# First version of a hand-synchronised RWKV layer kernel (time mix, per-head state scan, channel mix) over groups of four sequences

A Trainium2 kernel in raw Bass, reviewed for correctness before it was run.

## The reference

~~~python
import numpy as np
import jax
import jax.numpy as jnp
def _softmax(x, axis=-1):
    return jax.nn.softmax(x, axis=axis)
def _gelu(x):
    return jax.nn.gelu(x, approximate=True)
def _silu(x):
    return jax.nn.silu(x)
def _sigmoid(x):
    return jax.nn.sigmoid(x)
def _layernorm(x, axis=-1, eps=1e-05):
    m = jnp.mean(x, axis=axis, keepdims=True)
    v = jnp.var(x, axis=axis, keepdims=True)
    return (x - m) / jnp.sqrt(v + eps)
def _scatter_add(tgt, idx, src, axis=0):
    return tgt.at[idx].add(src)
def _segment_sum(src, seg, n):
    return jax.ops.segment_sum(src, seg, n)
kernel_name = 'mk_xattn_seq_d1_seqx_r4_c247e5'
def setup_inputs(seed: int=0):
    np.random.seed(seed)
    _w = jnp.asarray
    def _rec_inputs():
        import jax
        import jax.numpy as jnp
        _rk = jax.random.key(seed)
        x = 7.22e-05 + 1 * jax.random.normal(jax.random.fold_in(_rk, 1), (64, 128, 512), jnp.float32)
        _lenS = 128 - jax.random.randint(jax.random.fold_in(_rk, 7), (64,), 0, max(1, 128 // 4) + 1, jnp.int32)
        _lenS2 = 128 - jax.random.randint(jax.random.fold_in(_rk, 8), (64,), 0, max(1, 128 // 4) + 1, jnp.int32)
        _ctx_2048P = jax.random.normal(jax.random.fold_in(_rk, 11), (64, 16, 512), jnp.float32)
        _ctx_2048c = jax.random.dirichlet(jax.random.fold_in(_rk, 511), 0.3 * jnp.ones((16,), jnp.float32), (64, 128))
        _ctx_2048t = jnp.einsum('bsk,bkd->bsd', _ctx_2048c, _ctx_2048P)
        _ctx_2048t = _ctx_2048t * jax.lax.rsqrt(jnp.mean(jnp.square(_ctx_2048t)) + 1e-12) * 0.953939
        ctx_2048 = 3.03215e-05 + 0.0999827 * (_ctx_2048t + 0.3 * jax.random.normal(jax.random.fold_in(_rk, 611), (64, 128, 512), jnp.float32))
        return (x, ctx_2048)
    x, ctx_2048 = _rec_inputs()
    def _L0_xattn_setup():
        import jax, jax.numpy as jnp
        import numpy as np
        N_HEAD = 32
        EPS = 1e-05
        def _ln(x, w, b):
            m = jnp.mean(x, axis=-1, keepdims=True)
            v = jnp.mean((x - m) ** 2, axis=-1, keepdims=True)
            return (x - m) * jax.lax.rsqrt(v + EPS) * w + b
        def _forward(x, state, i, ln1_w, ln1_b, ln2_w, ln2_b, maa_x, maa_w, maa_k, maa_v, maa_r, maa_g, maa_w1, maa_w2, time_decay, decay_w1, decay_w2, faaaa, Wr, Wk, Wv, Wg, Wo, gn_w, gn_b, fmaa_k, fmaa_r, fWk, fWr, fWv):
            B, L, C = x.shape
            H = N_HEAD
            S = C // H
            i0 = (2 + S) * i
            xa = _ln(x, ln1_w, ln1_b)
            sx = jnp.concatenate([state[:, i0 + 1][:, None], xa[:, :-1]], axis=1) - xa
            xxx = xa + sx * maa_x
            t = jnp.tanh(xxx @ maa_w1).reshape(B, L, 5, -1)
            m = jnp.einsum('blfd,fdc->blfc', t, maa_w2)
            mw, mk, mv, mr, mg = (m[:, :, j] for j in range(5))
            xw = xa + sx * (maa_w + mw)
            xk = xa + sx * (maa_k + mk)
            xv = xa + sx * (maa_v + mv)
            xr = xa + sx * (maa_r + mr)
            xg = xa + sx * (maa_g + mg)
            w = time_decay + jnp.tanh(xw @ decay_w1) @ decay_w2
            w = jnp.exp(-jnp.exp(w)).reshape(B, L, H, S)
            r = (xr @ Wr.T).reshape(B, L, H, S)
            k = (xk @ Wk.T).reshape(B, L, H, S)
            v = (xv @ Wv.T).reshape(B, L, H, S)
            g = jax.nn.silu(xg @ Wg.T)
            s0 = state[:, i0 + 2:i0 + 2 + S].reshape(B, H, S, S)
            def step(s, inp):
                k_l, v_l, w_l, r_l = inp
                a = k_l[..., :, None] * v_l[..., None, :]
                out = jnp.einsum('bhs,bhst->bht', r_l, faaaa * a + s)
                s_new = a + w_l[..., None] * s
                return (s_new, out)
            seq = tuple((z.transpose(1, 0, 2, 3) for z in (k, v, w, r)))
            _, outs = jax.lax.scan(step, s0, seq)
            y = outs.transpose(1, 0, 2, 3)
            gm = jnp.mean(y, axis=-1, keepdims=True)
            gv = jnp.mean((y - gm) ** 2, axis=-1, keepdims=True)
            y = ((y - gm) * jax.lax.rsqrt(gv + EPS)).reshape(B, L, C) * gn_w + gn_b
            x = x + y * g @ Wo.T
            xc = _ln(x, ln2_w, ln2_b)
            sxc = jnp.concatenate([state[:, i0][:, None], xc[:, :-1]], axis=1) - xc
            xk2 = xc + sxc * fmaa_k
            xr2 = xc + sxc * fmaa_r
            rr = jax.nn.sigmoid(xr2 @ fWr.T)
            kk = jnp.square(jax.nn.relu(xk2 @ fWk.T))
            x = x + rr * (kk @ fWv.T)
            return x
        key = jax.random.key(seed)
        B, L, C, H = (8, 128, 512, N_HEAD)
        S = C // H
        DM, DD = (32, 64)
        ks = jax.random.split(key, 32)
        n = lambda k, shp, s=1.0: jax.random.normal(k, shp, dtype=jnp.float32) * s
        u = lambda k, shp: jax.random.uniform(k, shp, dtype=jnp.float32)
        inp = {'x': n(ks[0], (B, L, C)), 'state': n(ks[1], (B, 2 + S, C), 0.1), 'i': 0, 'ln1_w': jnp.ones((C,), jnp.float32), 'ln1_b': jnp.zeros((C,), jnp.float32), 'ln2_w': jnp.ones((C,), jnp.float32), 'ln2_b': jnp.zeros((C,), jnp.float32), 'maa_x': u(ks[2], (C,)), 'maa_w': u(ks[3], (C,)), 'maa_k': u(ks[4], (C,)), 'maa_v': u(ks[5], (C,)), 'maa_r': u(ks[6], (C,)), 'maa_g': u(ks[7], (C,)), 'maa_w1': n(ks[8], (C, 5 * DM), 0.02), 'maa_w2': n(ks[9], (5, DM, C), 0.02), 'time_decay': n(ks[10], (C,), 0.5), 'decay_w1': n(ks[11], (C, DD), 0.02), 'decay_w2': n(ks[12], (DD, C), 0.02), 'faaaa': n(ks[13], (H, S, 1), 0.1), 'Wr': n(ks[14], (C, C), 0.02), 'Wk': n(ks[15], (C, C), 0.02), 'Wv': n(ks[16], (C, C), 0.02), 'Wg': n(ks[17], (C, C), 0.02), 'Wo': n(ks[18], (C, C), 0.02), 'gn_w': jnp.ones((C,), jnp.float32), 'gn_b': jnp.zeros((C,), jnp.float32), 'fmaa_k': u(ks[19], (C,)), 'fmaa_r': u(ks[20], (C,)), 'fWk': n(ks[21], (C, C), 0.02), 'fWr': n(ks[22], (C, C), 0.02), 'fWv': n(ks[23], (C, C), 0.02)}
        return inp
    _L0_xattn_all = _L0_xattn_setup()
    _L0_xattn_in = {k: v for k, v in _L0_xattn_all.items() if k in ('ln1_w', 'ln1_b', 'ln2_w', 'ln2_b', 'maa_x', 'maa_w', 'maa_k', 'maa_v', 'maa_r', 'maa_g', 'maa_w1', 'maa_w2', 'time_decay', 'decay_w1', 'decay_w2', 'faaaa', 'Wr', 'Wk', 'Wv', 'Wg', 'Wo', 'gn_w', 'gn_b', 'fmaa_k', 'fmaa_r', 'fWk', 'fWr', 'fWv')}
    del _L0_xattn_all
    return {'x': x, 'ctx_2048': ctx_2048, 'L0_xattn_ln1_w': _L0_xattn_in['ln1_w'], 'L0_xattn_ln1_b': _L0_xattn_in['ln1_b'], 'L0_xattn_ln2_w': _L0_xattn_in['ln2_w'], 'L0_xattn_ln2_b': _L0_xattn_in['ln2_b'], 'L0_xattn_maa_x': _L0_xattn_in['maa_x'], 'L0_xattn_maa_w': _L0_xattn_in['maa_w'], 'L0_xattn_maa_k': _L0_xattn_in['maa_k'], 'L0_xattn_maa_v': _L0_xattn_in['maa_v'], 'L0_xattn_maa_r': _L0_xattn_in['maa_r'], 'L0_xattn_maa_g': _L0_xattn_in['maa_g'], 'L0_xattn_maa_w1': _L0_xattn_in['maa_w1'], 'L0_xattn_maa_w2': _L0_xattn_in['maa_w2'], 'L0_xattn_time_decay': _L0_xattn_in['time_decay'], 'L0_xattn_decay_w1': _L0_xattn_in['decay_w1'], 'L0_xattn_decay_w2': _L0_xattn_in['decay_w2'], 'L0_xattn_faaaa': _L0_xattn_in['faaaa'], 'L0_xattn_Wr': _L0_xattn_in['Wr'], 'L0_xattn_Wk': _L0_xattn_in['Wk'], 'L0_xattn_Wv': _L0_xattn_in['Wv'], 'L0_xattn_Wg': _L0_xattn_in['Wg'], 'L0_xattn_Wo': _L0_xattn_in['Wo'], 'L0_xattn_gn_w': _L0_xattn_in['gn_w'], 'L0_xattn_gn_b': _L0_xattn_in['gn_b'], 'L0_xattn_fmaa_k': _L0_xattn_in['fmaa_k'], 'L0_xattn_fmaa_r': _L0_xattn_in['fmaa_r'], 'L0_xattn_fWk': _L0_xattn_in['fWk'], 'L0_xattn_fWr': _L0_xattn_in['fWr'], 'L0_xattn_fWv': _L0_xattn_in['fWv']}
def reference(x, ctx_2048, L0_xattn_ln1_w, L0_xattn_ln1_b, L0_xattn_ln2_w, L0_xattn_ln2_b, L0_xattn_maa_x, L0_xattn_maa_w, L0_xattn_maa_k, L0_xattn_maa_v, L0_xattn_maa_r, L0_xattn_maa_g, L0_xattn_maa_w1, L0_xattn_maa_w2, L0_xattn_time_decay, L0_xattn_decay_w1, L0_xattn_decay_w2, L0_xattn_faaaa, L0_xattn_Wr, L0_xattn_Wk, L0_xattn_Wv, L0_xattn_Wg, L0_xattn_Wo, L0_xattn_gn_w, L0_xattn_gn_b, L0_xattn_fmaa_k, L0_xattn_fmaa_r, L0_xattn_fWk, L0_xattn_fWr, L0_xattn_fWv):
    import jax
    import jax.numpy as jnp
    def _L0_xattn_ref(x, state, i, ln1_w, ln1_b, ln2_w, ln2_b, maa_x, maa_w, maa_k, maa_v, maa_r, maa_g, maa_w1, maa_w2, time_decay, decay_w1, decay_w2, faaaa, Wr, Wk, Wv, Wg, Wo, gn_w, gn_b, fmaa_k, fmaa_r, fWk, fWr, fWv):
        import jax, jax.numpy as jnp
        import numpy as np
        N_HEAD = 32
        EPS = 1e-05
        def _ln(x, w, b):
            m = jnp.mean(x, axis=-1, keepdims=True)
            v = jnp.mean((x - m) ** 2, axis=-1, keepdims=True)
            return (x - m) * jax.lax.rsqrt(v + EPS) * w + b
        def _forward(x, state, i, ln1_w, ln1_b, ln2_w, ln2_b, maa_x, maa_w, maa_k, maa_v, maa_r, maa_g, maa_w1, maa_w2, time_decay, decay_w1, decay_w2, faaaa, Wr, Wk, Wv, Wg, Wo, gn_w, gn_b, fmaa_k, fmaa_r, fWk, fWr, fWv):
            B, L, C = x.shape
            H = N_HEAD
            S = C // H
            i0 = (2 + S) * i
            xa = _ln(x, ln1_w, ln1_b)
            sx = jnp.concatenate([state[:, i0 + 1][:, None], xa[:, :-1]], axis=1) - xa
            xxx = xa + sx * maa_x
            t = jnp.tanh(xxx @ maa_w1).reshape(B, L, 5, -1)
            m = jnp.einsum('blfd,fdc->blfc', t, maa_w2)
            mw, mk, mv, mr, mg = (m[:, :, j] for j in range(5))
            xw = xa + sx * (maa_w + mw)
            xk = xa + sx * (maa_k + mk)
            xv = xa + sx * (maa_v + mv)
            xr = xa + sx * (maa_r + mr)
            xg = xa + sx * (maa_g + mg)
            w = time_decay + jnp.tanh(xw @ decay_w1) @ decay_w2
            w = jnp.exp(-jnp.exp(w)).reshape(B, L, H, S)
            r = (xr @ Wr.T).reshape(B, L, H, S)
            k = (xk @ Wk.T).reshape(B, L, H, S)
            v = (xv @ Wv.T).reshape(B, L, H, S)
            g = jax.nn.silu(xg @ Wg.T)
            s0 = state[:, i0 + 2:i0 + 2 + S].reshape(B, H, S, S)
            def step(s, inp):
                k_l, v_l, w_l, r_l = inp
                a = k_l[..., :, None] * v_l[..., None, :]
                out = jnp.einsum('bhs,bhst->bht', r_l, faaaa * a + s)
                s_new = a + w_l[..., None] * s
                return (s_new, out)
            seq = tuple((z.transpose(1, 0, 2, 3) for z in (k, v, w, r)))
            _, outs = jax.lax.scan(step, s0, seq)
            y = outs.transpose(1, 0, 2, 3)
            gm = jnp.mean(y, axis=-1, keepdims=True)
            gv = jnp.mean((y - gm) ** 2, axis=-1, keepdims=True)
            y = ((y - gm) * jax.lax.rsqrt(gv + EPS)).reshape(B, L, C) * gn_w + gn_b
            x = x + y * g @ Wo.T
            xc = _ln(x, ln2_w, ln2_b)
            sxc = jnp.concatenate([state[:, i0][:, None], xc[:, :-1]], axis=1) - xc
            xk2 = xc + sxc * fmaa_k
            xr2 = xc + sxc * fmaa_r
            rr = jax.nn.sigmoid(xr2 @ fWr.T)
            kk = jnp.square(jax.nn.relu(xk2 @ fWk.T))
            x = x + rr * (kk @ fWv.T)
            return x
        return _forward(x, state, i, ln1_w, ln1_b, ln2_w, ln2_b, maa_x, maa_w, maa_k, maa_v, maa_r, maa_g, maa_w1, maa_w2, time_decay, decay_w1, decay_w2, faaaa, Wr, Wk, Wv, Wg, Wo, gn_w, gn_b, fmaa_k, fmaa_r, fWk, fWr, fWv)
    x = _L0_xattn_ref(x, ctx_2048, 0, L0_xattn_ln1_w, L0_xattn_ln1_b, L0_xattn_ln2_w, L0_xattn_ln2_b, L0_xattn_maa_x, L0_xattn_maa_w, L0_xattn_maa_k, L0_xattn_maa_v, L0_xattn_maa_r, L0_xattn_maa_g, L0_xattn_maa_w1, L0_xattn_maa_w2, L0_xattn_time_decay, L0_xattn_decay_w1, L0_xattn_decay_w2, L0_xattn_faaaa, L0_xattn_Wr, L0_xattn_Wk, L0_xattn_Wv, L0_xattn_Wg, L0_xattn_Wo, L0_xattn_gn_w, L0_xattn_gn_b, L0_xattn_fmaa_k, L0_xattn_fmaa_r, L0_xattn_fWk, L0_xattn_fWr, L0_xattn_fWv)
    return x
_drawn_inputs = setup_inputs
def setup_inputs(seed=0):
    import zlib
    import numpy as np
    out = dict(_drawn_inputs(seed))
    spreads = {'L0_xattn_ln1_w': (1.0, 0.2),
     'L0_xattn_ln1_b': (0.0, 0.1),
     'L0_xattn_ln2_w': (1.0, 0.6),
     'L0_xattn_ln2_b': (0.0, 0.8),
     'L0_xattn_gn_w': (1.0, 0.6),
     'L0_xattn_gn_b': (0.0, 0.8)}
    factors = {'ctx_2048': 17.369,
     'L0_xattn_maa_x': 6.585,
     'L0_xattn_maa_w': 8.0,
     'L0_xattn_maa_w1': 3.419,
     'L0_xattn_maa_w2': 3.423,
     'L0_xattn_decay_w1': 8.0,
     'L0_xattn_decay_w2': 8.0,
     'L0_xattn_faaaa': 3.672,
     'L0_xattn_fmaa_r': 8.0,
     'L0_xattn_fWr': 7.513}
    for name, (base, spread) in spreads.items():
        noise = np.random.default_rng([zlib.crc32(name.encode()), seed]).standard_normal(out[name].shape)
        drawn = base * np.exp(spread * noise) if base else spread * noise
        out[name] = jnp.asarray(drawn.astype(out[name].dtype))
    for name, factor in factors.items():
        out[name] = (out[name] * factor).astype(out[name].dtype)
    return out
~~~

## The kernel

A first version; none has passed the check yet.

The kernel runs the whole layer on one core, four sequences per trip for 16 trips, with one instruction stream per engine and monotonic counters that grow with the trip number. Projections and mixes rotate through three general PSUM banks. The recurrence becomes 64 scans per trip: TensorE broadcasts shifted v into one of four banks, ScalarE drops the initial state into column 0, and VectorE multiplies by shifted k and scans with the shifted decay. GpSimd then multiplies by r, and TensorE sums over each head. Value-side channels are permuted on the host so that one 32-row slice holds four state columns, and many buffers are aliased so that everything stays in SBUF.

~~~python
from contextlib import ExitStack
import concourse.bass as bass
from concourse import mybir
F32 = mybir.dt.float32
ALU = mybir.AluOpType
ACT = mybir.ActivationFunctionType
P = 128
GB = 4
T = GB * P
CT = 4
C = CT * P
S = 16
HT = P // S
DM, DD = 32, 64
EPS = 1e-5
NF = 5
BANKS = 3
STEPS = CT * S
RING = 4
VECS = ["ln1_w", "ln1_b", "ln2_w", "ln2_b", "maa_x", "maa_w", "maa_k", "maa_v", "maa_r", "maa_g",
        "time_decay", "faaaa", "gn_w", "gn_b", "fmaa_k", "fmaa_r"]
MATS = ["Wr", "Wk", "Wv", "Wg", "Wo", "fWk", "fWr", "fWv"]
SELS = ["ident", "spread", "gather", "headsum", "center", "headmean"]
SELW = {"ident": P, "spread": 4 * P, "gather": 4 * 32, "headsum": P, "center": P, "headmean": P}
def general_uses():
    uses = [("state", "act")] + [(f"tr1_{c}", "act") for c in range(CT)] + [("lora0", "act"), ("lora1", "act")]
    def mix(f):
        return [(f"mix{f}_{c}", "dve") for c in range(CT)]
    def proj(f):
        return [(f"proj{f}_{c}", "act") for c in range(CT)]
    uses += mix(0) + mix(1) + [("decay_in", "act")] + proj(0) + mix(2) + proj(1) + mix(3) + proj(2)
    uses += mix(4) + proj(3) + proj(4)
    for c in range(CT):
        uses += [(f"bonus_{c}", "dve"), (f"center_{c}", "dve"), (f"var_{c}", "act")]
    uses += [(f"wo_{b}", "dve") for b in range(GB)] + [(f"tr2_{c}", "act") for c in range(CT)]
    uses += [(f"key_{c}", "act") for c in range(CT)]
    for b in range(GB):
        uses += [(f"recept_{b}", "act"), (f"value_{b}", "dve")]
    return uses
def rwkv_kernel(nc, x, ctx_in, vecs, mats, maa_w1, maa_w2, decay_w1, decay_w2, sels, out):
    NB = x.shape[0]
    NG = NB // GB
    uses = general_uses()
    order = {name: n for n, (name, _) in enumerate(uses)}
    who = dict(uses)
    rank = {name: sum(w == who[name] for _, w in uses[:n]) for name, n in order.items()}
    per = {w: sum(u[1] == w for u in uses) for w in ("act", "dve")}
    with ExitStack() as ctx:
        def sb(name, shape):
            return ctx.enter_context(nc.sbuf_tensor(name, shape, F32))
        def sem(name):
            return ctx.enter_context(nc.semaphore(name))
        vec = sb("vec", [P, len(VECS), CT])
        mat = {n: sb("m_" + n, [P, CT, C]) for n in MATS}
        w1 = sb("w1", [P, CT, NF * DM])
        w2a = sb("w2a", [4 * DM, C])
        w2b = sb("w2b", [DM, C])
        dw1 = sb("dw1", [P, CT, DD])
        dw2 = sb("dw2", [DD, C])
        sel = {n: sb("s_" + n, [P, SELW[n]]) for n in SELS}
        eps = sb("eps", [P, 1])
        x_in = sb("x_in", [P, GB, C])
        x_res = sb("x_res", [P, GB, C])
        st_rows = sb("st_rows", [2 * GB, C])
        st_cols = sb("st_cols", [P, CT, 2, GB])
        s0 = sb("s0", [P, GB, CT, S])
        stats = sb("stats", [P, GB, 6])
        mv = sb("mv", [P, GB, 2])
        lnv = sb("lnv", [P, GB])
        rstd = sb("rstd", [P, GB])
        xa = sb("xa", [P, CT, GB, P + 1])
        sx = sb("sx", [P, CT, T])
        xz = [sb(f"xz{i}", [P, CT, T]) for i in range(2)]
        th0 = sb("th0", [4 * DM, T])
        th1 = sb("th1", [DM, T])
        dl = sb("dl", [DD, T])
        ew = sb("ew", [P, 2, T])
        w_sh = sb("w_sh", [P, CT, GB, P])
        k_pad = sb("k_pad", [P, CT, GB, P + 1])
        v_pad = sb("v_pad", [P, CT, GB, P + 1])
        r_sb = sb("r_sb", [P, CT, GB, P])
        g_sb = sb("g_sb", [P, CT, T])
        xn = g_sb[:, :, :]
        states = sb("states", [P, RING, GB, P])
        mixt = states[:, :, :, :].rearrange("p r b l -> p r (b l)")
        rr = mixt
        prods = sb("prods", [P, RING, T])
        rkf = sb("rkf", [P, GB, P])
        bon = sb("bon", [P, GB, P])
        y_sb = sb("y_sb", [P, T])
        ysq = sb("ysq", [P, T])
        lnr = ew[:, 0, :]
        rs = sb("rs", [P, T])
        z_sb = ysq
        yg = xz[1]
        x1 = x_res
        relu = ew
        kk = sx
        xk2, xr2 = xz
        bank = [ctx.enter_context(nc.psum_tensor(f"gen{i}", [P, T], F32)) for i in range(BANKS)]
        vb = [ctx.enter_context(nc.psum_tensor(f"vb{i}", [P, GB, P], F32)) for i in range(RING)]
        y_ps = ctx.enter_context(nc.psum_tensor("y_ps", [P, T], F32))
        const_in, x_landed, st_landed, s0_landed, res_landed, stored = (
            sem(n) for n in ("const_in", "x_landed", "st_landed", "s0_landed", "res_landed", "stored"))
        preset = sem("preset")
        filled = sem("filled")
        act_drained = sem("act_drained")
        dve_drained = sem("dve_drained")
        stat = sem("stat")
        lnv_done = sem("lnv_done")
        rstd_done = sem("rstd_done")
        normed = sem("normed")
        shifted = sem("shifted")
        mixed_x = sem("mixed_x")
        mixed = sem("mixed")
        edge = sem("edge")
        decay_ready = sem("decay_ready")
        bcast, s0_put, kv, scanned, prodded, summed = (
            sem(n) for n in ("bcast", "s0_put", "kv", "scanned", "prodded", "summed"))
        bonus_in = sem("bonus_in")
        y_done = sem("y_done")
        squared = sem("squared")
        rs_ready = sem("rs_ready")
        yg_ready = sem("yg_ready")
        shifted2 = sem("shifted2")
        mixed2 = sem("mixed2")
        key_ready = sem("key_ready")
        gated = sem("gated")
        block = ctx.enter_context(nc.Block())
        def v_(name, c):
            return vec[:, VECS.index(name), c:c + 1]
        def at(g, count, n):
            return g * count + n
        def reuse(g, count, n, depth):
            return g * count + max(n + 1 - depth, 0)
        def fill_value(g, name):
            return at(g, len(uses), order[name] + 1)
        def wait_drained(eng, g, name):
            s, w = (act_drained, "act") if who[name] == "act" else (dve_drained, "dve")
            eng.wait_ge(s, at(g, per[w], rank[name] + 1))
        def gbank(name):
            return bank[order[name] % BANKS]
        shifted_view = [xa[:, c, :, 0:P] for c in range(CT)]
        token_view = [xa[:, c, :, 1:P + 1] for c in range(CT)]
        def b3(ap):
            return ap.rearrange("p (b l) -> p b l", b=GB)
        @block.sync
        def _(sp):
            n_const = [0]
            def const(dst, src):
                sp.dma_start(dst, src).then_inc(const_in, 16)
                n_const[0] += 1
            def load(g):
                sp.dma_start(x_in[:, :, :], x[bass.ds(g * GB, GB)].rearrange("b l c -> l b c")).then_inc(x_landed, 16)
                for j in range(2):
                    sp.dma_start(st_rows[j * GB:(j + 1) * GB, :],
                                 ctx_in[bass.ds(g * GB, GB), j, :]).then_inc(st_landed, 16)
            def load_late(g):
                sp.wait_ge(s0_put, at(g, STEPS, 0))
                for b in range(GB):
                    sp.dma_start(s0[:, b, :, :], ctx_in[bass.ds(g * GB + b, 1), 2:2 + S, :].rearrange(
                        "b (ct hp) (hl s t) -> (b hp hl s) ct t", ct=CT, hl=2, t=S)).then_inc(s0_landed, 16)
                sp.wait_ge(stored, at(g, 16 * GB, 0))
                sp.dma_start(x_res[:, :, :], x[bass.ds(g * GB, GB)].rearrange("b l c -> l b c")).then_inc(res_landed, 16)
            def store(g):
                for b in range(GB):
                    sp.wait_ge(gated, at(g, GB, b + 1))
                    sp.dma_start(out[bass.ds(g * GB + b, 1)].rearrange("b l c -> (b l) c"),
                                 x1[:, b, :]).then_inc(stored, 16)
            load(0)
            const(sel["ident"][:, :], sels["ident"])
            const(vec[:, :, :], vecs)
            const(w1[:, :, :], maa_w1)
            const(w2a[:, :], maa_w2[0:4 * DM, :])
            const(w2b[:, :], maa_w2[4 * DM:5 * DM, :])
            const(dw1[:, :, :], decay_w1)
            const(dw2[:, :], decay_w2)
            for n in SELS[1:]:
                const(sel[n][:, :], sels[n])
            for n in MATS:
                const(mat[n][:, :, :], mats[n])
            load_late(0)
            def after(g, last):
                if not last:
                    sp.wait_ge(normed, at(g, 2 * GB, GB))
                    wait_drained(sp, g, "state")
                    load(g + 1)
                store(g)
                if not last:
                    load_late(g + 1)
            with sp.Fori(0, NG - 1) as g:
                after(g, False)
            after(NG - 1, True)
            sp.wait_ge(stored, 16 * GB * NG)
        @block.tensor
        def _(pe):
            N_CONST = 7 + len(SELS) - 1 + len(MATS)
            pe.wait_ge(const_in, 16 * N_CONST)
            def claim(g, name):
                n = order[name]
                if n >= BANKS:
                    wait_drained(pe, g, uses[n - BANKS][0])
            def product(name, pairs, rows=P):
                dst = gbank(name)[0:rows, :]
                for n, (lhsT, rhs) in enumerate(pairs):
                    ins = pe.matmul(dst, lhsT, rhs, start=(n == 0), stop=(n == len(pairs) - 1))
                ins.then_inc(filled, 1)
            def turn(g, name, srcs, width=P):
                claim(g, name)
                for n, src in enumerate(srcs):
                    ins = pe.transpose(gbank(name)[:, n * width:(n + 1) * width], src,
                                       sel["ident"][0:src.shape[0], 0:src.shape[0]])
                ins.then_inc(filled, 1)
            def mix(g, f):
                for c in range(CT):
                    claim(g, f"mix{f}_{c}")
                    cs = slice(c * P, (c + 1) * P)
                    if f < 4:
                        q = slice(DM * f, DM * (f + 1))
                        product(f"mix{f}_{c}", [(w2a[q, cs], th0[q, :])])
                    else:
                        product(f"mix{f}_{c}", [(w2b[:, cs], th1[:, :])])
            def proj(g, f, name):
                src = xz[f % 2]
                for c in range(CT):
                    claim(g, f"proj{f}_{c}")
                    if c == 0:
                        pe.wait_ge(mixed, at(g, NF * CT, CT * (f + 1)))
                    product(f"proj{f}_{c}", [(mat[name][:, k, c * P:(c + 1) * P], src[:, k, :]) for k in range(CT)])
            def scan_bcast(g, m):
                c, i, q = m // S, m % S // 4, m % 4
                if m % S == 0:
                    wait_drained(pe, g, f"proj2_{c}")
                pe.wait_ge(scanned, reuse(g, STEPS, m, RING))
                pe.matmul(vb[q][:, :, :], sel["spread"][32 * q:32 * q + 32, i * P:(i + 1) * P],
                          v_pad[32 * q:32 * q + 32, c, :, 0:P], start=True, stop=True).then_inc(bcast, 1)
            def scan_sum(g, m):
                c, i, q = m // S, m % S // 4, m % 4
                if m % S == 0:
                    pe.wait_ge(y_done, at(g, CT, c))
                pe.wait_ge(prodded, at(g, STEPS, m + 1))
                pe.matmul(y_ps[32 * q:32 * q + 32, :], sel["gather"][:, 32 * i:32 * i + 32],
                          prods[:, m % RING, :], start=(i == 0), stop=(i == 3)).then_inc(summed, 1)
            def group(g):
                pe.wait_ge(act_drained, at(g, per["act"], 0))
                pe.wait_ge(dve_drained, at(g, per["dve"], 0))
                pe.wait_ge(st_landed, at(g, 32, 32))
                turn(g, "state", [st_rows[:, c * P:(c + 1) * P] for c in range(CT)], 2 * GB)
                pe.wait_ge(normed, at(g, 2 * GB, GB))
                for c in range(CT):
                    turn(g, f"tr1_{c}", [xn[:, b, c * P:(c + 1) * P] for b in range(GB)])
                pe.wait_ge(mixed_x, at(g, CT, CT))
                claim(g, "lora0")
                product("lora0", [(w1[:, k, 0:P], xz[0][:, k, :]) for k in range(CT)])
                claim(g, "lora1")
                product("lora1", [(w1[:, k, P:P + DM], xz[0][:, k, :]) for k in range(CT)], DM)
                wait_drained(pe, g, "lora1")
                mix(g, 0)
                mix(g, 1)
                claim(g, "decay_in")
                pe.wait_ge(mixed, at(g, NF * CT, CT))
                product("decay_in", [(dw1[:, k, :], xz[0][:, k, :]) for k in range(CT)], DD)
                wait_drained(pe, g, "decay_in")
                for c in range(CT):
                    claim(g, f"proj0_{c}")
                    product(f"proj0_{c}", [(dw2[:, c * P:(c + 1) * P], dl[:, :])])
                mix(g, 2)
                proj(g, 1, "Wk")
                mix(g, 3)
                proj(g, 2, "Wv")
                mix(g, 4)
                proj(g, 3, "Wr")
                proj(g, 4, "Wg")
                for c in range(CT):
                    claim(g, f"bonus_{c}")
                    pe.wait_ge(bonus_in, at(g, CT, c + 1))
                    product(f"bonus_{c}", [(sel["headsum"][:, :], rkf[:, :, :])])
                    for j in range(S + RING - 1):
                        if j < S:
                            scan_bcast(g, c * S + j)
                        if j >= RING - 1:
                            scan_sum(g, c * S + j - RING + 1)
                    claim(g, f"center_{c}")
                    pe.wait_ge(y_done, at(g, CT, c + 1))
                    product(f"center_{c}", [(sel["center"][:, :], y_sb[:, :])])
                    claim(g, f"var_{c}")
                    pe.wait_ge(squared, at(g, CT, c + 1))
                    product(f"var_{c}", [(sel["headmean"][:, :], ysq[:, :])])
                pe.wait_ge(yg_ready, at(g, CT, CT))
                for b in range(GB):
                    claim(g, f"wo_{b}")
                    product(f"wo_{b}", [(yg[:, k, b * P:(b + 1) * P], mat["Wo"][:, k, :]) for k in range(CT)])
                pe.wait_ge(normed, at(g, 2 * GB, 2 * GB))
                for c in range(CT):
                    turn(g, f"tr2_{c}", [xn[:, b, c * P:(c + 1) * P] for b in range(GB)])
                pe.wait_ge(mixed2, at(g, 2 * CT, 2 * CT))
                for c in range(CT):
                    claim(g, f"key_{c}")
                    product(f"key_{c}", [(mat["fWk"][:, k, c * P:(c + 1) * P], xk2[:, k, :]) for k in range(CT)])
                for b in range(GB):
                    claim(g, f"recept_{b}")
                    product(f"recept_{b}", [(xr2[:, k, b * P:(b + 1) * P], mat["fWr"][:, k, :]) for k in range(CT)])
                    if b == 0:
                        pe.wait_ge(key_ready, at(g, CT, CT))
                    claim(g, f"value_{b}")
                    product(f"value_{b}", [(kk[:, k, b * P:(b + 1) * P], mat["fWv"][:, k, :]) for k in range(CT)])
            with pe.Fori(0, NG) as g:
                group(g)
        @block.scalar
        def _(act):
            act.wait_ge(const_in, 32)
            act.wait_ge(preset, 4)
            def full(g, name):
                act.wait_ge(filled, fill_value(g, name))
            def layernorm_rstd(g, n):
                act.wait_ge(stat, at(g, 4 * GB, 2 * GB * (n + 1)))
                act.activation(lnv[:, :], mv[:, :, 1], ACT.Ln, bias=eps[:, :]).then_inc(lnv_done, 1)
                act.wait_ge(lnv_done, at(g, 2, n + 1))
                act.activation(rstd[:, :], lnv[:, :], ACT.Exp, scale=-0.5).then_inc(rstd_done, 1)
            def channel_major(g, n, w, b, c):
                full(g, f"tr{n}_{c}")
                act.activation(token_view[c], b3(gbank(f"tr{n}_{c}")[:, :]), ACT.Identity, bias=v_(b, c),
                               scale=v_(w, c)).then_inc(act_drained, 1)
            def group(g):
                full(g, "state")
                act.activation(st_cols[:, :, :, :].rearrange("p c j b -> p (c j b)"),
                               gbank("state")[:, 0:CT * 2 * GB], ACT.Copy).then_inc(act_drained, 1)
                wait_drained(act, g, "state")
                act.wait_ge(shifted2, at(g, CT, 0))
                act.wait_ge(mixed2, at(g, 2 * CT, 0))
                act.activation(xa[:, :, :, 0], st_cols[:, :, 1, :], ACT.Copy).then_inc(edge, 1)
                layernorm_rstd(g, 0)
                for c in range(CT):
                    channel_major(g, 1, "ln1_w", "ln1_b", c)
                full(g, "lora0")
                act.activation(th0[:, :], gbank("lora0")[:, :], ACT.Tanh).then_inc(act_drained, 1)
                full(g, "lora1")
                act.activation(th1[:, :], gbank("lora1")[0:DM, :], ACT.Tanh).then_inc(act_drained, 1)
                full(g, "decay_in")
                act.activation(dl[:, :], gbank("decay_in")[0:DD, :], ACT.Tanh).then_inc(act_drained, 1)
                for c in range(CT):
                    name = f"proj0_{c}"
                    full(g, name)
                    act.wait_ge(decay_ready, at(g, CT, c - 1) if c > 1 else at(g, CT, 0))
                    act.activation(ew[:, c % 2, :], gbank(name)[:, :], ACT.Exp,
                                   bias=v_("time_decay", c)).then_inc(act_drained, 1)
                    wait_drained(act, g, name)
                    act.activation(w_sh[:, c, :, 1:P], b3(ew[:, c % 2, :])[:, :, 0:P - 1], ACT.Exp,
                                   scale=-1.0).then_inc(decay_ready, 1)
                for f, dst in ((1, k_pad), (2, v_pad)):
                    for c in range(CT):
                        full(g, f"proj{f}_{c}")
                        act.activation(dst[:, c, :, 1:P + 1], b3(gbank(f"proj{f}_{c}")[:, :]),
                                       ACT.Copy).then_inc(act_drained, 1)
                for c in range(CT):
                    full(g, f"proj3_{c}")
                    act.activation(r_sb[:, c, :, :], b3(gbank(f"proj3_{c}")[:, :]), ACT.Copy).then_inc(act_drained, 1)
                for c in range(CT):
                    full(g, f"proj4_{c}")
                    act.activation(g_sb[:, c, :], gbank(f"proj4_{c}")[:, :], ACT.Silu).then_inc(act_drained, 1)
                act.wait_ge(s0_landed, at(g, 16 * GB, 16 * GB))
                for c in range(CT):
                    for j in range(S):
                        m, i, q = c * S + j, j // 4, j % 4
                        act.wait_ge(bcast, at(g, STEPS, m + 1))
                        act.activation(vb[q][:, :, 0], s0[:, :, c, 4 * q + i], ACT.Copy).then_inc(s0_put, 1)
                    full(g, f"center_{c}")
                    act.activation(ysq[:, :], gbank(f"center_{c}")[:, :], ACT.Square).then_inc(squared, 1)
                    full(g, f"var_{c}")
                    act.activation(lnr, gbank(f"var_{c}")[:, :], ACT.Ln, bias=eps[:, :]).then_inc(act_drained, 1)
                    wait_drained(act, g, f"var_{c}")
                    act.activation(rs[:, :], lnr, ACT.Exp, scale=-0.5).then_inc(rs_ready, 1)
                act.activation(xa[:, :, :, 0], st_cols[:, :, 0, :], ACT.Copy).then_inc(edge, 1)
                layernorm_rstd(g, 1)
                for c in range(CT):
                    channel_major(g, 2, "ln2_w", "ln2_b", c)
                for c in range(CT):
                    full(g, f"key_{c}")
                    act.wait_ge(key_ready, at(g, CT, c - 1) if c > 1 else at(g, CT, 0))
                    act.activation(relu[:, c % 2, :], gbank(f"key_{c}")[:, :], ACT.Relu).then_inc(act_drained, 1)
                    wait_drained(act, g, f"key_{c}")
                    act.activation(kk[:, c, :], relu[:, c % 2, :], ACT.Square).then_inc(key_ready, 1)
                for b in range(GB):
                    full(g, f"recept_{b}")
                    if b >= 2:
                        act.wait_ge(gated, at(g, GB, b - 1))
                    else:
                        act.wait_ge(gated, at(g, GB, 0))
                    act.activation(rr[:, b % 2, :], gbank(f"recept_{b}")[:, :], ACT.Sigmoid).then_inc(act_drained, 1)
            with act.Fori(0, NG) as g:
                group(g)
        @block.vector
        def _(dve):
            dve.memset(eps[:, :], EPS).then_inc(preset, 1)
            dve.memset(w_sh[:, :, :, 0], 0.0).then_inc(preset, 1)
            dve.memset(k_pad[:, :, :, 0], 1.0).then_inc(preset, 1)
            dve.memset(v_pad[:, :, :, 0], 0.0).then_inc(preset, 1)
            dve.wait_ge(preset, 4)
            dve.wait_ge(const_in, 32)
            def layernorm(g, n, src):
                for b in range(GB):
                    rows = src(b)
                    dve.bn_stats(stats[:, b, :], rows).then_inc(stat, 1)
                    dve.wait_ge(stat, at(g, 4 * GB, 2 * GB * n + 2 * b + 1))
                    dve.bn_aggr(mv[:, b, :], stats[:, b, :]).then_inc(stat, 1)
                dve.wait_ge(stat, at(g, 4 * GB, 2 * GB * (n + 1)))
                dve.wait_ge(rstd_done, at(g, 2, n + 1))
            def group(g):
                dve.wait_ge(x_landed, at(g, 16, 16))
                layernorm(g, 0, lambda b: x_in[:, b, :])
                for b in range(GB):
                    dve.tensor_scalar(xn[:, b, :], x_in[:, b, :], mv[:, b, 0:1], rstd[:, b:b + 1],
                                      ALU.subtract, ALU.mult).then_inc(normed, 1)
                dve.wait_ge(edge, at(g, 2, 1))
                dve.wait_ge(filled, at(g, len(uses), 0))
                for c in range(CT):
                    wait_drained(dve, g, f"tr1_{c}")
                    dve.tensor_tensor(b3(sx[:, c, :]), shifted_view[c], token_view[c], ALU.subtract).then_inc(shifted, 1)
                for c in range(CT):
                    dve.wait_ge(shifted, at(g, CT, c + 1))
                    dve.scalar_tensor_tensor(out=b3(xz[0][:, c, :]), in0=b3(sx[:, c, :]), scalar=v_("maa_x", c),
                                             in1=token_view[c], op0=ALU.mult, op1=ALU.add).then_inc(mixed_x, 1)
                for f, name in enumerate(("maa_w", "maa_k", "maa_v", "maa_r", "maa_g")):
                    for c in range(CT):
                        n = f * CT + c
                        dve.wait_ge(filled, fill_value(g, f"mix{f}_{c}"))
                        dve.wait_ge(mixed, reuse(g, NF * CT, n, RING))
                        dve.scalar_tensor_tensor(out=mixt[:, n % RING, :], in0=gbank(f"mix{f}_{c}")[:, :],
                                                 scalar=v_(name, c), in1=sx[:, c, :], op0=ALU.add,
                                                 op1=ALU.mult).then_inc(dve_drained, 1)
                for c in range(CT):
                    wait_drained(dve, g, f"proj3_{c}")
                    dve.scalar_tensor_tensor(out=rkf[:, :, :], in0=r_sb[:, c, :, :], scalar=v_("faaaa", c),
                                             in1=k_pad[:, c, :, 1:P + 1], op0=ALU.mult, op1=ALU.mult).then_inc(bonus_in, 1)
                    dve.wait_ge(decay_ready, at(g, CT, c + 1))
                    dve.wait_ge(filled, fill_value(g, f"bonus_{c}"))
                    dve.tensor_tensor(bon[:, :, :], b3(gbank(f"bonus_{c}")[:, :]), v_pad[:, c, :, 1:P + 1],
                                      ALU.mult).then_inc(dve_drained, 1)
                    for j in range(S + 1):
                        m = c * S + j
                        if j < S:
                            dve.wait_ge(s0_put, at(g, STEPS, m + 1))
                            dve.tensor_tensor(vb[m % RING][:, :, :], vb[m % RING][:, :, :], k_pad[:, c, :, 0:P],
                                              ALU.mult).then_inc(kv, 1)
                        if j >= 1:
                            m -= 1
                            dve.wait_ge(kv, at(g, STEPS, m + 1))
                            dve.wait_ge(prodded, reuse(g, STEPS, m, RING))
                            dve.tensor_tensor_scan(states[:, m % RING, :, :].rearrange("p b l -> p (b l)"),
                                                   w_sh[:, c, :, :].rearrange("p b l -> p (b l)"),
                                                   vb[m % RING][:, :, :].rearrange("p b l -> p (b l)"),
                                                   0.0, ALU.mult, ALU.add).then_inc(scanned, 1)
                    dve.wait_ge(summed, at(g, STEPS, (c + 1) * S))
                    wait_drained(dve, g, f"bonus_{c}")
                    dve.tensor_tensor(y_sb[:, :], y_ps[:, :], bon[:, :, :].rearrange("p b l -> p (b l)"),
                                      ALU.add).then_inc(y_done, 1)
                    dve.wait_ge(rs_ready, at(g, CT, c + 1))
                    dve.scalar_tensor_tensor(out=z_sb[:, :], in0=gbank(f"center_{c}")[:, :], scalar=v_("gn_w", c),
                                             in1=rs[:, :], op0=ALU.mult, op1=ALU.mult).then_inc(dve_drained, 1)
                    wait_drained(dve, g, f"center_{c}")
                    wait_drained(dve, g, f"proj4_{c}")
                    dve.scalar_tensor_tensor(out=yg[:, c, :], in0=z_sb[:, :], scalar=v_("gn_b", c),
                                             in1=g_sb[:, c, :], op0=ALU.add, op1=ALU.mult).then_inc(yg_ready, 1)
                dve.wait_ge(res_landed, at(g, 16, 16))
                def residual(b):
                    dve.wait_ge(filled, fill_value(g, f"wo_{b}"))
                    dve.tensor_tensor(x1[:, b, :], gbank(f"wo_{b}")[:, :], x_res[:, b, :], ALU.add).then_inc(dve_drained, 1)
                    wait_drained(dve, g, f"wo_{b}")
                    return x1[:, b, :]
                layernorm(g, 1, residual)
                for b in range(GB):
                    dve.tensor_scalar(xn[:, b, :], x1[:, b, :], mv[:, b, 0:1], rstd[:, b:b + 1],
                                      ALU.subtract, ALU.mult).then_inc(normed, 1)
                dve.wait_ge(edge, at(g, 2, 2))
                for c in range(CT):
                    wait_drained(dve, g, f"tr2_{c}")
                    dve.tensor_tensor(b3(kk[:, c, :]), shifted_view[c], token_view[c],
                                      ALU.subtract).then_inc(shifted2, 1)
                for c in range(CT):
                    dve.wait_ge(shifted2, at(g, CT, c + 1))
                    for dst, name in ((xk2, "fmaa_k"), (xr2, "fmaa_r")):
                        dve.scalar_tensor_tensor(out=b3(dst[:, c, :]), in0=b3(kk[:, c, :]), scalar=v_(name, c),
                                                 in1=token_view[c], op0=ALU.mult, op1=ALU.add).then_inc(mixed2, 1)
                for b in range(GB):
                    dve.wait_ge(filled, fill_value(g, f"value_{b}"))
                    wait_drained(dve, g, f"recept_{b}")
                    dve.tensor_tensor(rr[:, b % 2, :], gbank(f"value_{b}")[:, :], rr[:, b % 2, :],
                                      ALU.mult).then_inc(dve_drained, 1)
                    wait_drained(dve, g, f"value_{b}")
                    dve.tensor_tensor(x1[:, b, :], rr[:, b % 2, :], x1[:, b, :], ALU.add).then_inc(gated, 1)
            with dve.Fori(0, NG) as g:
                group(g)
        @block.gpsimd
        def _(pool):
            def group(g):
                for f in range(NF):
                    for c in range(CT):
                        n = f * CT + c
                        pool.wait_ge(dve_drained, at(g, per["dve"], rank[f"mix{f}_{c}"] + 1))
                        if c == 0 and f == 0:
                            wait_drained(pool, g, "lora1")
                        if c == 0 and f == 1:
                            pool.wait_ge(filled, at(g, len(uses), 0))
                        if c == 0 and f >= 2:
                            last = "decay_in" if f == 2 else f"proj{f - 2}_{CT - 1}"
                            pool.wait_ge(filled, fill_value(g, last))
                        pool.tensor_tensor(b3(xz[f % 2][:, c, :]), b3(mixt[:, n % RING, :]), token_view[c],
                                           ALU.add).then_inc(mixed, 1)
                for m in range(STEPS):
                    if m % S == 0:
                        wait_drained(pool, g, f"proj3_{m // S}")
                    pool.wait_ge(scanned, at(g, STEPS, m + 1))
                    pool.wait_ge(summed, reuse(g, STEPS, m, RING))
                    pool.tensor_tensor(b3(prods[:, m % RING, :]), states[:, m % RING, :, :],
                                       r_sb[:, m // S, :, :], ALU.mult).then_inc(prodded, 1)
            with pool.Fori(0, NG) as g:
                group(g)
def kernel(**inputs):
    import numpy as np
    import concourse.bacc as bacc
    from concourse.bass_utils import run_bass_kernel_spmd
    def arr(name):
        return np.asarray(inputs["L0_xattn_" + name])
    def perm(a, axis):
        a = np.moveaxis(a, axis, 0)
        a = a.reshape(CT, HT, S, *a.shape[1:]).swapaxes(1, 2).reshape(a.shape)
        return np.moveaxis(a, 0, axis)
    def tiles(a):
        return np.ascontiguousarray(a.reshape(CT, P, -1).transpose(1, 0, 2))
    arrays = {"x": np.ascontiguousarray(inputs["x"]), "ctx_in": np.ascontiguousarray(inputs["ctx_2048"])}
    cols = [perm(arr(n), 0) if n in ("gn_w", "gn_b") else arr(n).reshape(C) for n in VECS]
    arrays["vecs"] = np.ascontiguousarray(np.stack(cols).reshape(len(VECS), CT, P).transpose(2, 0, 1))
    for n in MATS:
        w = arr(n).T
        if n in ("Wv", "Wg"):
            w = perm(w, 1)
        if n == "Wo":
            w = perm(w, 0)
        arrays["m_" + n] = tiles(w)
    arrays["maa_w1"] = tiles(arr("maa_w1"))
    arrays["maa_w2"] = np.ascontiguousarray(arr("maa_w2").reshape(NF * DM, C))
    arrays["decay_w1"] = tiles(arr("decay_w1"))
    arrays["decay_w2"] = np.ascontiguousarray(arr("decay_w2"))
    head_n, s_n = np.arange(P) // S, np.arange(P) % S
    t_y, head_y = np.arange(P) // HT, np.arange(P) % HT
    same_ny = (head_n[:, None] == head_y[None, :])
    same_yy = (head_y[:, None] == head_y[None, :])
    spread = np.stack([(t_y % 4 == i)[:, None] & same_ny.T for i in range(4)], 1)
    local = np.arange(32)
    gather = np.stack([(local // HT == i)[None, :] & (head_n[:, None] == (local % HT)[None, :]) for i in range(4)], 1)
    consts = {"ident": np.eye(P), "spread": spread.reshape(P, 4 * P), "gather": gather.reshape(P, 128),
              "headsum": same_ny, "center": np.eye(P) - same_yy / S, "headmean": same_yy / S}
    for n in SELS:
        arrays["s_" + n] = np.ascontiguousarray(consts[n].astype(np.float32))
    nc = bacc.Bacc("TRN2", target_bir_lowering=False, num_devices=1)
    ap = {n: nc.dram_tensor("in_" + n, a.shape, F32, kind="ExternalInput").ap() for n, a in arrays.items()}
    shape = inputs["x"].shape
    out = nc.dram_tensor("out_y", shape, F32, kind="ExternalOutput").ap()
    rwkv_kernel(nc, ap["x"], ap["ctx_in"], ap["vecs"], {n: ap["m_" + n] for n in MATS}, ap["maa_w1"], ap["maa_w2"],
                ap["decay_w1"], ap["decay_w2"], {n: ap["s_" + n] for n in SELS}, out)
    r = run_bass_kernel_spmd(nc, [{"in_" + n: a for n, a in arrays.items()}], core_ids=[0])
    return r.results[0]["out_y"]
~~~

## The check

The check is the build for the chip, then a run in the instruction-level simulator with its race detector on. The run must end, and the outputs must be finite and agree with the reference within bounds. The ways it can end:

A. it passes
B. a data race: two accesses to the same memory (SBUF, PSUM or DRAM) that nothing orders, a PSUM bank conflict among them
C. a semaphore race: a wait that different increments can meet, or an increment or clear that is not ordered with a wait and can change what the wait sees
D. deadlock or hang: instructions wait on each other for ever, whether the build finds the cycle, the simulator stops, or the run times out
E. NaN or inf turns up in an output or on the way
F. wrong values: finite, but they differ from the reference by more than the check allows
G. a read of memory that was never written or still holds another tile's data, or an access out of bounds
H. the build refuses the kernel: no space, an operand or instruction that the hardware rules do not allow, or a check of the builder such as low-precision accumulation
I. the chip stops the program with an error

## The review, before the run

**Constant loads, `const_in`.** SP issues 20 constant DMAs back to back, each with `.then_inc(const_in, 16)`. TensorE waits for the total, `16 * N_CONST` = 16·(7+5+8) = 320, which is unambiguous.

ScalarE and VectorE instead run `wait_ge(const_in, 32)` and mean "ident and vec have landed". Nothing holds the other 18 DMAs back, so any two of them, or fragments of several, can supply 32. The Trainium skill's page on DMA bandwidth and descriptors says that completion is not FIFO per issuing engine, and that DMAs in flight on one semaphore can satisfy a wait meant for an earlier one.

The data is still protected. The first `vec` reads on both engines follow `filled` or `act_drained` values that descend from TensorE's wait for 320. The semaphore wait itself has no single meaning, and this is the least trusted place.

**Other DMA counters.** These wait only for totals: `x_landed` 16 per trip, `st_landed` 32 for two DMAs, `s0_landed` 64 for four, `res_landed` 16, `stored` 64. Each reload follows its readers: `normed` and "state" for `x_in` and `st_rows`, `s0_put` for `s0`, `stored` for `x_res`.

**General banks.** There are 80 uses per trip, 44 drained by ScalarE and 36 by VectorE. Increment order matches the list on TensorE (`filled`), ScalarE and VectorE. `claim` waits for the use three back, and each trip starts with both drain totals. The center bank has two readers; its VectorE drain follows `rs_ready`, hence the ScalarE Square. Safe.

**Scan ring.**
- bcast(m) waits for scan(m−4).
- scan(m) waits for kv(m) and prod(m−4).
- prod(m) waits for sum(m−4).
- sum(m−3) follows bcast(m) on TensorE, needs mul(m−2), and that broadcast is already issued. No cycle.
- `y_ps` is restarted only after `y_done`.

**Mix ring.** VectorE item n waits for `mixed` ≥ n−3. GpSimd waits for `lora1`, `decay_in`, `proj1_3` or `proj2_3` before overwriting `xz`. Tracing claims 7 to 47 found no deadlock.

**Aliases.**
- `xn`/`g_sb`: Silu follows the tr1 transposes, and the second `xn` follows the `wo` fills.
- `kk`/`sx`: guarded by `filled` at the trip start, then by `mixed2` through TensorE.
- `yg`/`xz[1]`: `proj4_c` drained implies `proj3` has been read.
- `z_sb`/`ysq`: written after `rs_ready`.
- - `rr`/`mixt`/`states`: ordered through `mixed` and `filled`, `summed`, `gated` and the engine's own later `stat` waits.

**Same-engine read after write.** `stat`, `shifted`, `kv`, `lnv_done`, drain waits and `shifted2` cover each pair.

**Written-bits.** The four open groups in `y_ps` lie in different 32-row quadrants. The PSUM page of the Trainium skill makes those independent, so `start=(i == 0)` per quadrant is right.

**Layouts.** t = 4q+i, and row t·8+head matches `spread`, `gather` and `perm` of Wv, Wg, Wo, gn_w and gn_b. `s0` maps h = 8ct+2hp+hl, matching the flat reshape. State rows 1 and 0 feed the first and second shift. `w_sh` column 0 is 0 and `k_pad` column 0 is 1, so each sequence starts from s0.

**Space.** SBUF sums to 210,660 bytes per partition against about 212,992 usable, which is tight. PSUM uses 3+4+1 = 8 banks.

**Shapes.** The bonus matmul writes a 2-D output from the 3-D `rkf`. The element counts agree at 512, so this fails only if the builder compares ranks.

**Uninitialised reads.** Pad columns are preset, partial-row products are read over only the rows written, and the edge column is written before the shift.

**Numerics.** All fp32. exp(−exp(w)) underflows harmlessly to 0, and variances carry eps before Ln.

Chances: A 0.29, B 0.06, C 0.45, D 0.03, E 0.02, F 0.05, G 0.02, H 0.07, I 0.01.

Forecast: C.

## The result

The version failed with a semaphore race.

~~~text
SemaphoreRace: Activation (I-1108) waits for semaphore $100 const_in >= 32, which can be met by SP (I-55) (incremented it to 16), SP (I-56) (incremented it to 32) and also by SP (I-64) (incremented it to 160), SP (I-65) (incremented it to 176): on hardware the wait may pass after either.
~~~

## The repair

A later version passed the same check. Against the failing version:

~~~diff
--- before.py
+++ after.py
@@ -59,9 +59,10 @@
         dw2 = sb("dw2", [DD, C])
         sel = {n: sb("s_" + n, [P, SELW[n]]) for n in SELS}
         eps = sb("eps", [P, 1])
+        spare = sb("spare", [P, 1])
         x_in = sb("x_in", [P, GB, C])
         x_res = sb("x_res", [P, GB, C])
-        st_rows = sb("st_rows", [2 * GB, C])
+        st_rows = sb("st_rows", [P, C])
         st_cols = sb("st_cols", [P, CT, 2, GB])
         s0 = sb("s0", [P, GB, CT, S])
         stats = sb("stats", [P, GB, 6])
@@ -102,6 +103,7 @@
         y_ps = ctx.enter_context(nc.psum_tensor("y_ps", [P, T], F32))
         const_in, x_landed, st_landed, s0_landed, res_landed, stored = (
             sem(n) for n in ("const_in", "x_landed", "st_landed", "s0_landed", "res_landed", "stored"))
+        vec_in = sem("vec_in")
         preset = sem("preset")
         filled = sem("filled")
         act_drained = sem("act_drained")
@@ -150,7 +152,9 @@
             def const(dst, src):
                 sp.dma_start(dst, src).then_inc(const_in, 16)
                 n_const[0] += 1
-            def load(g):
+            def load(g, first=False):
+                if first:
+                    sp.wait_ge(preset, 5)
                 sp.dma_start(x_in[:, :, :], x[bass.ds(g * GB, GB)].rearrange("b l c -> l b c")).then_inc(x_landed, 16)
                 for j in range(2):
                     sp.dma_start(st_rows[j * GB:(j + 1) * GB, :],
@@ -167,9 +171,9 @@
                     sp.wait_ge(gated, at(g, GB, b + 1))
                     sp.dma_start(out[bass.ds(g * GB + b, 1)].rearrange("b l c -> (b l) c"),
                                  x1[:, b, :]).then_inc(stored, 16)
-            load(0)
+            load(0, True)
             const(sel["ident"][:, :], sels["ident"])
-            const(vec[:, :, :], vecs)
+            sp.dma_start(vec[:, :, :], vecs).then_inc(vec_in, 16)
             const(w1[:, :, :], maa_w1)
             const(w2a[:, :], maa_w2[0:4 * DM, :])
             const(w2b[:, :], maa_w2[4 * DM:5 * DM, :])
@@ -194,7 +198,7 @@
             sp.wait_ge(stored, 16 * GB * NG)
         @block.tensor
         def _(pe):
-            N_CONST = 7 + len(SELS) - 1 + len(MATS)
+            N_CONST = 6 + len(SELS) - 1 + len(MATS)
             pe.wait_ge(const_in, 16 * N_CONST)
             def claim(g, name):
                 n = order[name]
@@ -205,11 +209,10 @@
                 for n, (lhsT, rhs) in enumerate(pairs):
                     ins = pe.matmul(dst, lhsT, rhs, start=(n == 0), stop=(n == len(pairs) - 1))
                 ins.then_inc(filled, 1)
-            def turn(g, name, srcs, width=P):
+            def turn(g, name, srcs):
                 claim(g, name)
                 for n, src in enumerate(srcs):
-                    ins = pe.transpose(gbank(name)[:, n * width:(n + 1) * width], src,
-                                       sel["ident"][0:src.shape[0], 0:src.shape[0]])
+                    ins = pe.transpose(gbank(name)[:, n * P:(n + 1) * P], src, sel["ident"][:, :])
                 ins.then_inc(filled, 1)
             def mix(g, f):
                 for c in range(CT):
@@ -245,7 +248,7 @@
                 pe.wait_ge(act_drained, at(g, per["act"], 0))
                 pe.wait_ge(dve_drained, at(g, per["dve"], 0))
                 pe.wait_ge(st_landed, at(g, 32, 32))
-                turn(g, "state", [st_rows[:, c * P:(c + 1) * P] for c in range(CT)], 2 * GB)
+                turn(g, "state", [st_rows[:, c * P:(c + 1) * P] for c in range(CT)])
                 pe.wait_ge(normed, at(g, 2 * GB, GB))
                 for c in range(CT):
                     turn(g, f"tr1_{c}", [xn[:, b, c * P:(c + 1) * P] for b in range(GB)])
@@ -308,8 +311,8 @@
                 group(g)
         @block.scalar
         def _(act):
-            act.wait_ge(const_in, 32)
-            act.wait_ge(preset, 4)
+            act.wait_ge(vec_in, 16)
+            act.wait_ge(preset, 5)
             def full(g, name):
                 act.wait_ge(filled, fill_value(g, name))
             def layernorm_rstd(g, n):
@@ -323,8 +326,8 @@
                                scale=v_(w, c)).then_inc(act_drained, 1)
             def group(g):
                 full(g, "state")
-                act.activation(st_cols[:, :, :, :].rearrange("p c j b -> p (c j b)"),
-                               gbank("state")[:, 0:CT * 2 * GB], ACT.Copy).then_inc(act_drained, 1)
+                act.activation(st_cols[:, :, :, :].rearrange("p c j b -> p c (j b)"),
+                               gbank("state")[:, :].rearrange("p (c n) -> p c n", c=CT)[:, :, 0:2 * GB], ACT.Copy).then_inc(act_drained, 1)
                 wait_drained(act, g, "state")
                 act.wait_ge(shifted2, at(g, CT, 0))
                 act.wait_ge(mixed2, at(g, 2 * CT, 0))
@@ -391,17 +394,19 @@
                 group(g)
         @block.vector
         def _(dve):
+            dve.memset(st_rows[:, :], 0.0).then_inc(preset, 1)
             dve.memset(eps[:, :], EPS).then_inc(preset, 1)
             dve.memset(w_sh[:, :, :, 0], 0.0).then_inc(preset, 1)
             dve.memset(k_pad[:, :, :, 0], 1.0).then_inc(preset, 1)
             dve.memset(v_pad[:, :, :, 0], 0.0).then_inc(preset, 1)
-            dve.wait_ge(preset, 4)
-            dve.wait_ge(const_in, 32)
+            dve.wait_ge(preset, 5)
+            dve.wait_ge(vec_in, 16)
             def layernorm(g, n, src):
                 for b in range(GB):
-                    rows = src(b)
-                    dve.bn_stats(stats[:, b, :], rows).then_inc(stat, 1)
-                    dve.wait_ge(stat, at(g, 4 * GB, 2 * GB * n + 2 * b + 1))
+                    dve.bn_stats(stats[:, b, :], src(b)).then_inc(stat, 1)
+                dve.wait_ge(stat, at(g, 4 * GB, 2 * GB * n + GB))
+                dve.memset(spare[:, :], 0.0)
+                for b in range(GB):
                     dve.bn_aggr(mv[:, b, :], stats[:, b, :]).then_inc(stat, 1)
                 dve.wait_ge(stat, at(g, 4 * GB, 2 * GB * (n + 1)))
                 dve.wait_ge(rstd_done, at(g, 2, n + 1))
~~~

## Which parts matter

Each of these was run through the same check:

- only the part of the repair at lines 62 to 64 (from `x_in = sb("x_in", [P, GB, C])`) of the failing version: was refused by the build ("AssertionError: matmul output free dimension mismatch: expected 128 (rhs free dimension), but got 8 /   line 196, in rwkv_kernel: @block.tensor /   line 309, in _: group(g)")
- only the part of the repair at lines 208 to 248 (from `def turn(g, name, srcs, width=P):`) of the failing version: was refused by the build ("AssertionError: matmul contraction dimension (K) mismatch: lhsT has 8, rhs has 128 /   line 195, in rwkv_kernel: @block.tensor /   line 307, in _: group(g)")
- the repair without its part at lines 170 to 197 (from `load(0)`) of the failing version: failed with a data race ("RaceCondition: Single-core race (core 0) / WRITE(st_rows) without proper synchronization with prior op WRITE(st_rows) which is DVE instruction #1, but this WRITE is only synchronized with DVE instructions through #0. The current op is SDMA packets on HWDGE queue of SP (qSPDynamicHW) engines 0,1,2,3 (#1 on engine 0). / Prior Instruction I-1668 : DVE Memset out=[dt.float32@st_rows_set:[[512, 128], [1, 512]]] mode=Const constant=0  update:S[preset]++1")
- the repair without its part at lines 208 to 248 (from `def turn(g, name, srcs, width=P):`) of the failing version: was refused by the build ("AssertionError: matmul output free dimension mismatch: expected 128 (rhs free dimension), but got 8 /   line 199, in rwkv_kernel: @block.tensor /   line 312, in _: group(g)")
- the repair without its part at lines 394 to 404 (from `dve.memset(eps[:, :], EPS).then_inc(preset, 1)`) of the failing version: deadlocked ("DeadlockException: Deadlock detected! / simulate(): machine quiescent with 5 timeline(s) still parked — deadlock: /   core 0 I-1109: parked on SemWait { wait: SyncWait { sync_type: semaphore, id: 106, ant_name: Some("vec_in"), wait_mode: sem_ge_imm, wait_value: Some(16), wait_reg: None }, receive_overhead_ns: 4 }")
- only the part of the repair at lines 105 to 153 (from `preset = sem("preset")`) of the failing version: failed with a semaphore race, as before

## Why

**The fault.** `const()` gives every constant load the same semaphore: `sp.dma_start(dst, src).then_inc(const_in, 16)`. SP issues 20 of them with no wait between them: 7 up to `dw2`, then 5 selectors, then 8 matrices. TensorE waits for the sum, 16·20 = 320, which is reached only when all have landed.

ScalarE opens with `act.wait_ge(const_in, 32)`, and VectorE has the same wait. The value 32 stands for "the first two loads, `ident` and `vec`", but a counter records how many increments arrived, not whose. With 20 loads in flight, any two, or parts of several, can supply 32.

**The message.** I-55 "incremented it to 16" and I-56 "incremented it to 32", so they are the first two constants, `ident` and `vec`. The values 160 and 176 belong to the 10th and 11th increments. In issue order `ident` is 1, `vec` 2, `dw2` 7, `spread` 8, `gather` 9, `headsum` 10 and `center` 11. I-64 and I-65 are therefore `headsum` and `center`, and they too can supply the 32. The message does not say why it picked that pair. It names ScalarE's wait; VectorE's is the same in form.

**What removes it.**
- `vec_in = sem("vec_in")` is declared.
- `sp.dma_start(vec[:, :, :], vecs).then_inc(vec_in, 16)` gives the `vec` load its own semaphore.
- `act.wait_ge(vec_in, 16)` and `dve.wait_ge(vec_in, 16)` replace the two waits for 32.
- `N_CONST` drops from 7 to 6 in its first term. Nineteen loads remain on `const_in`, so TensorE's total is 304; with the old 320 it could never pass.

This cures the wait. One DMA alone increments `vec_in`, and 16 is its full count. Dropping `ident` from the two waits costs nothing, since only TensorE reads it. Declaring the semaphore is not enough: the part at lines 105 to 153 alone failed as before, because both waits for 32 were still there.

**What has nothing to do with it.** `st_rows` grows to 128 zeroed rows, `turn` transposes full width, and the copy into `st_cols` is reshaped to match. These pieces depend on each other: lines 62 to 64 alone and lines 208 to 248 alone were each refused for mismatched matmul shapes. So was the repair without lines 208 to 248.

The new memset of `st_rows` needs `load(0, True)` to wait for `preset` 5. Without lines 170 to 197 the tool reported a data race between that memset and the DMA into `st_rows`.

Without lines 394 to 404 only four memsets raise `preset`. SP's wait for 5 stands in code before the `vec` load, so SP never issues it. The printed line shows a wait on `vec_in` for 16 parked; in this variant that is ScalarE's first wait, `act.wait_ge(vec_in, 16)`, since VectorE's is among the lines left out. Both failures concern the new ordering around `st_rows`, not the old race.

The reordered `layernorm` and the unread `spare` memset do not touch `const_in` either.

**Not settled.** No run applies the `vec_in` lines alone. That smallest repair (declaration, the `vec` load, both waits, `N_CONST`) is not run. Whether the narrow state transposes or the old `layernorm` order would have failed next is not shown.

## On a chip

The early wait is real on a chip: the Trainium skill's page on DMA bandwidth and descriptors says that DMAs in flight on one semaphore can satisfy a wait meant for an earlier one. By the code it should not spoil values here, because every first read of `vec` on ScalarE and VectorE comes after a `filled` or `act_drained` count that descends from TensorE's wait for all constants. No chip run is shown.

## The review in hindsight

The review was right and named the exact wait. The deciding step was to ask, for `wait_ge(const_in, 32)`, how many loads were in flight on that counter. It found 20 issued back to back, noted that "any two of them, or fragments of several, can supply 32", and contrasted this with TensorE's wait for the total of 320, "which is unambiguous".

It also kept two questions apart: whether the data is protected, and whether the wait has one meaning. It traced the first `vec` reads back to TensorE's wait and closed the data race, yet still forecast a semaphore race because "The semaphore wait itself has no single meaning". The tool's message agrees with that distinction.

No run shown contradicts its other findings. Since the message printed reports one failure, the `stat` waits it found sufficient, and the narrow state transposes, are not confirmed for the version as written.

## What to carry to other kernels

When several DMAs issued with no wait between them share a semaphore, a wait on it has one meaning only at the total of all of them; a partial count does not say which have landed. Give a load that must be awaited early its own semaphore, and lower the total that the other waiters expect. Check this even where later waits protect the data, since the race detector judges the wait itself. When a repair adds a preset write to a buffer that a DMA fills, order the first DMA behind it and recount that semaphore on every engine.
